# A change to a kernel

A Trainium2 kernel in raw Bass. Each change is traced through the code before it is run; then its result is given, and at the end why.

## The inputs

From the reference program:

~~~python
kernel_name = 'mk_adj_ffn_d1_adj_r2_bff4db'
_drawn_inputs = setup_inputs
def setup_inputs(seed: int=0):
    np.random.seed(seed)
    _w = jnp.asarray
    def _rec_inputs():
        import jax
        import jax.numpy as jnp
        _gk = jax.random.key(seed)
        x = -0.0002928 + 1 * jax.random.normal(jax.random.fold_in(_gk, 1), (64, 128, 128), jnp.float32)
        _w = (1.0 + jnp.arange(128, dtype=jnp.float32)) ** (-0.5)
        _w = _w / _w.mean()
        _pij = jnp.clip(0.03125 * _w[:, None] * _w[None, :], 0.0, 1.0)
        _a = jax.random.uniform(jax.random.fold_in(_gk, 2), (64, 128, 128)) < _pij
        adj = _a.astype(jnp.int32)
        return (x, adj)
    x, adj = _rec_inputs()
    def _L0_gnn_setup():
        import jax, jax.numpy as jnp
        import numpy as np
        ALPHA = 0.2
        NEG_BIG = -9000000000000000.0
        key = jax.random.key(seed)
        k1, k2, k3, k4 = jax.random.split(key, 4)
        B, N, Fin, Fout = (8, 1024, 128, 128)
        h = jax.random.normal(k1, (B, N, Fin), dtype=jnp.float32)
        adj = jax.random.randint(k2, (B, N, N), 0, 2, dtype=jnp.int32)
        gain = 1.414
        limW = gain * np.sqrt(6.0 / (Fin + Fout))
        W = jax.random.uniform(k3, (Fin, Fout), dtype=jnp.float32, minval=-limW, maxval=limW)
        lima = gain * np.sqrt(6.0 / (2 * Fout + 1))
        a = jax.random.uniform(k4, (2 * Fout, 1), dtype=jnp.float32, minval=-lima, maxval=lima)
        return {'h': h, 'adj': adj, 'W': W, 'a': a}
    _L0_gnn_all = _L0_gnn_setup()
    _L0_gnn_in = {k: v for k, v in _L0_gnn_all.items() if k in ('W', 'a')}
    del _L0_gnn_all
    def _L0_ffn_setup():
        import jax, jax.numpy as jnp
        import numpy as np
        D_MODEL = 128
        N_EXPERTS = 16
        HIDDEN = 256
        SCALE = 0.02
        key = jax.random.key(seed)
        ks = jax.random.split(key, 5)
        x = jax.random.normal(ks[0], (4, 4096, D_MODEL), dtype=jnp.float32)
        gate_w = jax.random.normal(ks[1], (D_MODEL, N_EXPERTS), dtype=jnp.float32) * SCALE
        gate_b = jnp.zeros((N_EXPERTS,), dtype=jnp.float32)
        w1 = jax.random.normal(ks[2], (N_EXPERTS, D_MODEL, HIDDEN), dtype=jnp.float32) * SCALE
        w2 = jax.random.normal(ks[3], (N_EXPERTS, D_MODEL, HIDDEN), dtype=jnp.float32) * SCALE
        w3 = jax.random.normal(ks[4], (N_EXPERTS, HIDDEN, D_MODEL), dtype=jnp.float32) * SCALE
        return {'x': x, 'gate_w': gate_w, 'gate_b': gate_b, 'w1': w1, 'w2': w2, 'w3': w3}
    _L0_ffn_all = _L0_ffn_setup()
    _L0_ffn_in = {k: v for k, v in _L0_ffn_all.items() if k in ('gate_w', 'gate_b', 'w1', 'w2', 'w3')}
    del _L0_ffn_all
    return {'x': x, 'adj': adj, 'L0_gnn_W': _L0_gnn_in['W'], 'L0_gnn_a': _L0_gnn_in['a'], 'L0_ffn_gate_w': _L0_ffn_in['gate_w'], 'L0_ffn_gate_b': _L0_ffn_in['gate_b'], 'L0_ffn_w1': _L0_ffn_in['w1'], 'L0_ffn_w2': _L0_ffn_in['w2'], 'L0_ffn_w3': _L0_ffn_in['w3']}
def setup_inputs(seed=0):
    import zlib
    import numpy as np
    out = dict(_drawn_inputs(seed))
    spreads = {'L0_ffn_gate_b': (0.0, 0.8)}
    factors = {'L0_ffn_gate_w': 8.0, 'L0_ffn_w1': 8.0, 'L0_ffn_w2': 8.0, 'L0_ffn_w3': 8.0}
    for name, (base, spread) in spreads.items():
        noise = np.random.default_rng([zlib.crc32(name.encode()), seed]).standard_normal(out[name].shape)
        drawn = base * np.exp(spread * noise) if base else spread * noise
        out[name] = jnp.asarray(drawn.astype(out[name].dtype))
    for name, factor in factors.items():
        out[name] = (out[name] * factor).astype(out[name].dtype)
    return out
~~~

## The kernel

This version passes the check below. Parts that the changes do not touch are left out, as marked.

~~~python
from contextlib import ExitStack
import concourse.bass as bass
from concourse import mybir
F32 = mybir.dt.float32
F32R = mybir.dt.float32r
F16 = mybir.dt.float16
BF16 = mybir.dt.bfloat16
I32 = mybir.dt.int32
U32 = mybir.dt.uint32
ALU = mybir.AluOpType
ACT = mybir.ActivationFunctionType
AX_X = mybir.AxisListType.X
P = 128
# ... lines 14 to 16 left out
def gnn_moe_kernel(nc, x, adj, gnn_w, gnn_a, gate_w, gate_b, w1, w2, w3, out):
    B, N, D = x.shape
    E, _, H = w1.shape
    assert N == P and D == P and H == 2 * P and E == 16
    Q = 4
    GROUPS = B // Q
    TOKENS = B * N
# ... lines 24 to 36 stand in the diff
            return ctx.enter_context(nc.sbuf_tensor(name, shape, dt))
        def sem(name):
            return ctx.enter_context(nc.semaphore(name))
        bank = [ctx.enter_context(nc.psum_tensor(f"bank{i}", [P, 512], F32)) for i in range(8)]
        hT_ps, z_ps, wh_ps, pT_ps, o_ps, h2T_ps, logit_ps, rank_ps = bank
        xT_ps, mlp_ps, gT_ps, y_ps = bank[0:2], bank[2:4], bank[4:6], bank[6:8]
        x_all = sb("x_all", [P, B * D], F32)
# ... lines 44 to 46 left out
        w3s = sb("w3s", [P, E * 2 * D], F32)
        ident = sb("ident", [P, P], F32)
        ident_b = sb("ident_b", [P, P], BF16)
        before = sb("before", [P, P], F16)
# ... lines 51 to 60 stand in the diff
        a_col = sb("a_col", [P, 2], F32)
        a_rep = sb("a_rep", [P, 2, P], F32)
# ... lines 63 to 65 left out
        adj_s = sb("adj_s", [P, 2, Q * N], I32)
        mask = sb("mask", [P, 2, Q * N], BF16)
# ... lines 68 to 80 left out
        neg_e = sb("neg_e", [P, Q * N], F32)
        neg_max = sb("neg_max", [P, 2, Q], F32)
        prob = sb("prob", [P, Q * N], F32)
        row_sum = sb("row_sum", [P, 2, Q], F32)
        inv_sum = sb("inv_sum", [P, Q], F32)
        probT = sb("probT", [P, Q * N], F32)
        v1m = sb("v1m", [P, Q * D], F32)
        exp_v = sb("exp_v", [P, Q * D], F32)
        pre = sb("pre", [P, Q * D], F32)
        pay = sb("pay", [P, 2, K, Q, ROW], F32)
        h2T = sb("h2T", [P, Q * N], F32)
# ... lines 92 to 98 stand in the diff
        count = sb("count", [P, E], F16)
# ... lines 100 to 108 stand in the diff
        ntile_i = sb("ntile_i", [P, E], I32)
        ntile_f = sb("ntile_f", [P, E], F32)
# ... lines 111 to 123 stand in the diff
        silu = sb("silu", [P, 2, H], F32)
# ... lines 125 to 133 stand in the diff
        gnn_in = sem("gnn_in")
        gate_in = sem("gate_in")
        adj_in = [sem(f"adj_in{i}") for i in range(2)]
        w12_in = [sem(f"w12_in{i}") for i in range(2)]
        w3_in = sem("w3_in")
        scattered = [[sem(f"scattered{i}_{k}") for k in range(K)] for i in range(2)]
# ... lines 140 to 147 stand in the diff
        gwT_copied = sem("gwT_copied")
        a_spread = sem("a_spread")
# ... lines 150 to 170 left out
        x2_done = sem("x2_done")
        pay0_done = sem("pay0_done")
        pay1_done = sem("pay1_done")
# ... lines 174 to 192 left out
        gap_done = sem("gap_done")
        each_chosen = sem("each_chosen")
        group_n_done = sem("group_n_done")
        rank_of_done = sem("rank_of_done")
        pos_f_done = sem("pos_f_done")
# ... lines 198 to 208 stand in the diff
        mlp_done = sem("mlp_done")
        silu_done = sem("silu_done")
        hid_done = sem("hid_done")
        hidT_done = sem("hidT_done")
# ... lines 213 to 221 stand in the diff
        def wait_apart(eng, *counts):
            counts = [(s, n if isinstance(n, int) else eng.to_reg(n)) for s, n in counts]
            eng.wait_ge(pool_const, 2)
            for s, n in counts:
                wait(eng, s, n)
        def valid(n, end):
            return not isinstance(n, int) or 0 <= n < end
        def iterations(eng, body):
            for it in range(-2, 4):
                body(it, it % 2)
            with eng.Fori(0, (GROUPS - 6) // 2) as trip:
# ... lines 233 to 236 left out
        def tiles(eng, body):
# ... lines 238 to 246 left out
            for j in range(2):
                body(TILES // U, j)
        def tile_at(trip, j, ahead):
            trip, j = trip + (j + ahead) // U, (j + ahead) % U
            return trip * U + j, trip, j
        def slot_sent(g, slot):
            return 8 * Q * (g - slot)
        def cols(t, g, n=Q * D):
            return t[:, bass.ds(g * n, n)]
        def fill_up(eng, first, end):
            ends = [eng.alloc_register(f"end{e}") for e in range(first, end)]
            eng.wait_ge(end_done, 1)
# ... lines 259 to 265 stand in the diff
            x_v = x.rearrange("b n f -> n b f")
            adj_v = adj.rearrange("b n m -> n b m")
            def load_x(g):
                sp.dma_start(x_all[:, g * Q * D:(g + 1) * Q * D].rearrange("p (q f) -> p q f", q=Q),
                             x_v[:, g * Q:(g + 1) * Q, :]).then_inc(x_in[sum(g >= n for n in X_STARTS[1:])], 16)
            def load_weights(e, slot):
                wait(sp, w12_lo_done, e - 1)
                for w, column in ((w1, 0), (w2, H)):
                    sp.dma_start(w12[:, slot, column:column + H],
                                 w[bass.ds(e, 1), :, :].rearrange("e d h -> (e d) h")).then_inc(w12_in[slot], 16)
                sp.dma_start(w3s[:, bass.ds(e * (2 * D), 2 * D)].rearrange("p (c d) -> p c d", c=2),
                             w3[bass.ds(e, 1), :, :].rearrange("e (c p) d -> p (e c) d", c=2)).then_inc(w3_in, 16)
            def load_adj(g, slot):
                wait(sp, mask_done, g - 1)
                sp.dma_start(adj_s[:, slot, :].rearrange("p (q m) -> p q m", q=Q),
                             adj_v[:, bass.ds(g * Q, Q), :]).then_inc(adj_in[slot], 16)
            load_x(0)
            sp.dma_start(gw[:, :], gnn_w).then_inc(gnn_in, 16)
            sp.dma_start(a_col[:, :], gnn_a.rearrange("(k f) o -> f (k o)", k=2),
                         allow_slow_non_contiguous=True).then_inc(gnn_in, 16)
            load_adj(0, 0)
            load_x(1)
            load_adj(1, 1)
            sp.dma_start(gate_ws[:, :], gate_w).then_inc(gate_in, 16)
            for q in range(Q):
# ... lines 291 to 341 stand in the diff
            nc.gpsimd.affine_select(out=ident[:, :], in_=ident[:, :], compare_op=ALU.not_equal, fill=1.0,
                                    base=0, pattern=[[-1, P]], channel_multiplier=1)
            nc.gpsimd.affine_select(out=before[:, :], in_=before[:, :], compare_op=ALU.is_gt, fill=0.0,
# ... lines 345 to 358 stand in the diff
                            out=rows_dram, out_offset=bass.IndirectOffsetOnAxis(
                                ap=pos[:, slot, k, q:q + 1].bitcast(U32), axis=0),
                            in_=pay[:, slot, k, q, :], in_offset=None,
                        ).then_inc(scattered[slot][k], 16)
# ... lines 363 to 384 stand in the diff
            pe.wait_ge(gnn_in, 32)
            nc.tensor.transpose(hT_ps[:, 0:P], gw[:, :], ident[:, :]).then_inc(gwT_done, 1)
# ... lines 387 to 392 left out
            def body(it, s):
                g = it
                if valid(g, GROUPS):
                    pe.wait_ge(h_done, g + 1)
                    wait(pe, hT_copied, g)
# ... lines 398 to 401 left out
                if valid(g, GROUPS):
                    pe.wait_ge(pT_copied, g + 1)
                    pe.wait_ge(wh_copied, g + 1)
                    wait(pe, v_done, g)
# ... lines 406 to 410 left out
                if valid(g, GROUPS):
                    pe.wait_ge(pay0_done, g + 1)
                    wait(pe, h2T_copied, g)
# ... lines 414 to 417 left out
                if valid(g, GROUPS):
                    pe.wait_ge(hT_copied, g + 1)
                    wait(pe, e_done, g)
# ... lines 421 to 423 left out
                if valid(g, GROUPS):
                    pe.wait_ge(prob_done, g + 1)
                    wait(pe, pT_copied, g)
# ... lines 427 to 438 left out
                if valid(g, GROUPS):
# ... lines 440 to 442 left out
                    wait(pe, logit_copied, g)
# ... lines 444 to 450 left out
                if valid(g, GROUPS):
                    wait(pe, wh_copied, g)
# ... lines 453 to 457 left out
                if valid(g, GROUPS):
                    pe.wait_ge(chosen_done, g + 1)
                    wait(pe, count_done, g)
                    wait(pe, rank_of_done, g)
                    nc.tensor.matmul(rank_ps[:, 0:Q * E], before[:, :], chosen_h[:, :, :], start=True, stop=False,
                                     skip_group_check=True)
                    nc.tensor.matmul(rank_ps[:, 0:Q * E], ones_h[:, :], count[:, :].unsqueeze(1).to_broadcast([P, Q, E]),
# ... lines 465 to 468 left out
                    last.then_inc(rank_done, 1)
            iterations(pe, body)
# ... lines 471 to 480 stand in the diff
            expert_reg = [pe.alloc_register(f"expert{j}") for j in range(U)]
            expert = {}
            def load_expert(trip, j):
                pe.reg_load(expert_reg[j], table_e[j:j + 1, bass.ds(trip, 1)])
            def read_expert(j):
                expert[j] = pe.snap(expert_reg[j], min_val=0, max_val=E - 1)
            load_expert(0, 0)
            def tile(trip, j):
                n, tr, m = tile_at(trip, j, 2)
                if valid(n, TILES):
                    pe.wait_ge(rows_in[m], tr * 16 + 16)
                    nc.tensor.transpose(xT_ps[m % 2][:, 0:P], rows[:, m, 0:D], ident[:, :]).then_inc(xT_done, 1)
                n, tr, m = tile_at(trip, j, -2)
                if valid(n, TILES):
# ... lines 495 to 498 left out
                    wait(pe, y_copied, n - 1)
# ... lines 500 to 503 left out
                n, tr, m = tile_at(trip, j, -1)
# ... lines 505 to 510 left out
                n, tr, m = tile_at(trip, j, 1)
# ... lines 512 to 519 left out
                n, tr, m = tile_at(trip, j, 2)
# ... lines 521 to 524 left out
        def _(act):
            nc.scalar.preload_act_table_set("natural_log_exp_and_others")
            act.wait_ge(gwT_done, 1)
            nc.scalar.activation(gwT[:, :], hT_ps[:, 0:P], ACT.Copy).then_inc(gwT_copied, 1)
            act.wait_ge(wa_done, 1)
            nc.scalar.activation(wa_rep[:, :, :], z_ps[:, 0:2 * P], ACT.Copy).then_inc(wa_copied, 1)
            def body(it, s):
                g = it
                if valid(g, GROUPS):
                    act.wait_ge(hT_done, g + 1)
                    wait(act, wh_done, g)
                    nc.scalar.activation(hT[:, :], hT_ps[:, :], ACT.Copy).then_inc(hT_copied, 1)
                g = it - 1
                if valid(g, GROUPS):
                    act.wait_ge(e_done, g + 1)
                    wait(act, pT_done, g)
# ... lines 541 to 546 left out
                if valid(g, GROUPS):
                    act.wait_ge(v_done, g + 1)
                    wait(act, x2_done, g)
                    nc.scalar.activation(exp_v[:, :], v1m[:, :], ACT.Exp, bias=ones_e[:, 0:1]).then_inc(exp_done, 1)
                g = it - 3
                if valid(g, GROUPS):
                    act.wait_ge(h2T_done, g + 1)
                    wait(act, logit_done, g)
                    nc.scalar.activation(h2T[:, :], h2T_ps[:, :], ACT.Copy).then_inc(h2T_copied, 1)
                g = it + 1
                if valid(g, GROUPS):
                    wait_apart(act, (rstd_done, g + 1),
                               (hT_done, g))
                    for q in range(Q):
                        last = nc.scalar.activation(h[:, q * D:(q + 1) * D], x_all[:, bass.ds(g * (Q * D) + q * D, D)],
                                                    ACT.Identity, bias=shift[:, Q + q:Q + q + 1],
                                                    scale=rstd[:, Q + q:Q + q + 1])
                    last.then_inc(h_done, 1)
                g = it - 1
                if valid(g, GROUPS):
                    act.wait_ge(pT_done, g + 1)
                    wait(act, o_done, g)
                    nc.scalar.activation(probT[:, :], pT_ps[:, :], ACT.Copy).then_inc(pT_copied, 1)
                g = it
                if valid(g, GROUPS):
                    act.wait_ge(z_done, g + 1)
                    wait(act, e_done, g)
                    nc.scalar.activation(relu_z[:, :], z_ps[:, :], ACT.Relu, scale=1 / ALPHA - 1).then_inc(relu_done, 1)
                if valid(it + 2, GROUPS) or valid(it - 2, GROUPS):
# ... lines 576 to 578 left out
                    nc.scalar.activation(rs0[:, :], lnv[:, :], ACT.Exp, scale=-0.5).then_inc(rs_done, 1)
                e = it - 1
                if valid(e, E):
                    wait_apart(act, (w12_in[1 - s], (e - (1 - s)) * 16 + 32))
                    nc.scalar.activation(w12_split[:, bass.ds(e * W, 2 * H)], w12[:, 1 - s, :], ACT.Copy).then_inc(w12_hi_done, 1)
                g = it
                if valid(g, GROUPS):
# ... lines 586 to 591 stand in the diff
                    if not isinstance(g, int) or g >= 2:
                        counts += [(scattered[s][0], slot_sent(g, s))]
                    wait_apart(act, *counts)
                    for q in range(Q):
                        last = nc.scalar.activation(pay[:, s, 0, q, 0:D], x_all[:, bass.ds(g * (Q * D) + q * D, D)],
# ... lines 597 to 604 stand in the diff
                n, tr, m = tile_at(trip, j, 0)
                if valid(n, TILES):
                    act.wait_ge(mlp_done, n + 1)
                    wait(act, hid_done, n - 1)
                    nc.scalar.activation(silu[:, m % 2, :], mlp_ps[m % 2][:, 0:H], ACT.Silu).then_inc(silu_done, 1)
                n, tr, m = tile_at(trip, j, 2)
                if valid(n, TILES):
                    act.wait_ge(xT_done, n + 1)
                    wait(act, mlp_done, n - 1)
                    nc.scalar.activation(xT_hi[:, m % 2, :], xT_ps[m % 2][:, 0:P], ACT.Copy).then_inc(xT_hi_done, 1)
# ... lines 615 to 637 stand in the diff
            dve.wait_ge(gnn_in, 32)
            for k in range(2):
                last = nc.vector.tensor_copy(a_rep[:, k, :], a_col[:, k:k + 1].to_broadcast([P, P]))
            last.then_inc(a_spread, 1)
            def body(it, s):
                newton = valid(it + 2, GROUPS) or valid(it - 2, GROUPS)
                g = it - 2
                if valid(g, GROUPS):
                    xg = cols(x_all, g)
                    dve.wait_ge(prob_done, g + 1)
                    nc.vector.reciprocal(inv_sum[:, :], row_sum[:, s, :]).then_inc(inv_done, 1)
                    dve.wait_ge(o_done, g + 1)
                    dve.wait_ge(inv_done, g + 1)
                    wait(dve, exp_done, g)
                    nc.vector.tensor_tensor(v1m[:, :].rearrange("p (q d) -> p q d", q=Q),
                                            o_ps[:, :].rearrange("p (q d) -> p q d", q=Q),
                                            inv_sum[:, :].unsqueeze(2).to_broadcast([P, Q, D]),
                                            ALU.mult).then_inc(v_done, 1)
                m = it + 1
                if valid(m, GROUPS):
                    dve.wait_ge(adj_in[1 - s], (m - (1 - s)) * 8 + 16)
                    wait(dve, z_done, m - 1)
                    nc.vector.tensor_scalar(mask[:, 1 - s, :], adj_s[:, 1 - s, :], 0, NEG_BIG, ALU.is_le, ALU.mult)\
                        .then_inc(mask_done, 1)
                if valid(g, GROUPS):
                    dve.wait_ge(v_done, g + 1)
                    nc.vector.scalar_tensor_tensor(pre[:, :], v1m[:, :], -1.0, xg, ALU.max, ALU.add).then_inc(pre_done, 1)
                g = it - 3
                if valid(g, GROUPS):
                    counts = [(pay0_done, g + 1)]
                    if not isinstance(g, int) or g >= 2:
# ... lines 669 to 675 stand in the diff
                    dve.wait_ge(exp_done, g + 1)
                    dve.wait_ge(pre_done, g + 1)
                    nc.vector.scalar_tensor_tensor(xg, exp_v[:, :], 1.0, pre[:, :], ALU.min, ALU.add)\
                        .then_inc(x2_done, 1)
                n = it + 2
                if valid(n, GROUPS):
                    for part, start in enumerate(X_STARTS):
                        if isinstance(n, int) and n == start:
# ... lines 684 to 688 left out
                if valid(g, GROUPS):
                    wait_apart(dve, (x2_done, g + 1))
# ... lines 691 to 707 left out
                if valid(g, GROUPS):
                    dve.wait_ge(logit_done, g + 1)
                    nc.vector.tensor_copy(logits[:, :, :], logit_ps[:, 0:Q * E]).then_inc(logit_copied, 1)
                    wait_apart(dve, (logit_copied, g + 1))
                    for q in range(Q):
# ... lines 713 to 718 stand in the diff
                if newton:
                    dve.wait_ge(rs_done, it + 3)
                    nc.vector.scalar_tensor_tensor(rs1[:, :], mv[:, :, 1], EPS, rs0[:, :], ALU.add, ALU.mult)\
                        .then_inc(rs1_done, 1)
                if valid(g, GROUPS):
                    dve.wait_ge(top_i_done, g + 1)
                    nc.vector.tensor_tensor(
                        chosen[:, :, :, :],
                        expert_no[:, :].unsqueeze(1).unsqueeze(1).to_broadcast([P, K, Q, E]),
                        top_i[:, :, 0:K].rearrange("p q k -> p k q").unsqueeze(3).to_broadcast([P, K, Q, E]),
                        ALU.is_equal).then_inc(each_chosen, 1)
                if newton:
# ... lines 731 to 739 stand in the diff
                    if valid(it + 1, GROUPS):
                        wait(dve, h_done, it + 2)
                    nc.vector.scalar_tensor_tensor(rstd[:, :], rs2[:, :], 1.5, rs0[:, :], ALU.add, ALU.mult)\
                        .then_inc(r_done, 1)
                if valid(g, GROUPS):
                    dve.wait_ge(each_chosen, g + 1)
                    wait(dve, rank_done, g)
                    nc.vector.tensor_tensor(chosen_h[:, :, :], chosen[:, 0, :, :], chosen[:, 1, :, :], ALU.add)\
                        .then_inc(chosen_done, 1)
                if newton:
                    dve.wait_ge(r_done, it + 3)
                    nc.vector.scalar_tensor_tensor(shift[:, :], mv[:, :, 0], -1.0, rstd[:, :], ALU.mult, ALU.mult)\
                        .then_inc(rstd_done, 1)
                if valid(g, GROUPS):
# ... lines 754 to 759 stand in the diff
                               (prob_done, g))
                    for q in range(Q):
                        last = nc.vector.tensor_tensor_reduce(
# ... lines 763 to 768 stand in the diff
                    nc.vector.tensor_tensor(w12_split[:, bass.ds(e * W + 2 * H, 2 * H)], w12[:, 1 - s, :],
                                            w12_split[:, bass.ds(e * W, 2 * H)].bitcast(F32),
                                            ALU.subtract).then_inc(w12_lo_done, 1)
                g = it - 3
                if valid(g, GROUPS):
                    dve.wait_ge(rank_done, g + 1)
                    nc.vector.tensor_tensor(
                        rank_of[:, :, :, :],
                        rank_ps[:, 0:Q * E].rearrange("p (q e) -> p q e", q=Q).unsqueeze(1).to_broadcast([P, K, Q, E]),
# ... lines 778 to 783 stand in the diff
                    nc.vector.tensor_copy(pos[:, 1 - s, :, :], pos_f[:, :, :]).then_inc(pos_done, 1)
            iterations(dve, body)
            dve.wait_ge(total_done, 1)
            nc.vector.tensor_copy(end_i[:, :], rank_ps[:, 0:E]).then_inc(end_done, 1)
            nc.vector.scalar_tensor_tensor(cnt_i[:, :], rank_ps[:, 0:E], float(P - 1), region_no[:, :],
                                           ALU.add, ALU.subtract).then_inc(tab_step, 1)
            dve.wait_ge(tab_step, 1)
            nc.vector.tensor_scalar(ntile_i[:, :], cnt_i[:, :], 7, None, ALU.arith_shift_right).then_inc(tab_step, 1)
            dve.wait_ge(tab_step, 2)
            nc.vector.tensor_copy(ntile_f[:, :], ntile_i[:, :]).then_inc(tab_step, 1)
            dve.wait_ge(tab_step, 3)
            nc.vector.tensor_tensor_scan(last_tile[:, :], ones_e[:, :], ntile_f[:, :], 0.0, ALU.mult, ALU.add)
# ... lines 796 to 825 stand in the diff
                    dve.wait_ge(silu_done, n + 1)
                    wait(dve, hidT_done, n - 1)
                    nc.vector.tensor_tensor(hid[:, m % 2, :], silu[:, m % 2, :], mlp_ps[m % 2][:, H:2 * H], ALU.mult)\
                        .then_inc(hid_done, 1)
                n, tr, m = tile_at(trip, j, -1)
                if valid(n, TILES):
                    dve.wait_ge(hidT_done, n + 1)
                    wait(dve, y_done, n - 1)
                    nc.vector.tensor_copy(hidT[:, m % 2, :], gT_ps[m % 2][:, 0:H]).then_inc(hidT_copied, 1)
                n, tr, m = tile_at(trip, j, 2)
                if valid(n, TILES):
                    dve.wait_ge(xT_hi_done, n + 1)
# ... lines 838 to 864 stand in the diff
    import concourse.bacc as bacc
    from concourse.bass_utils import run_bass_kernel_spmd
    nc = bacc.Bacc("TRN2", target_bir_lowering=False, num_devices=1)
    arrays, args = {}, []
    for name in _INS:
        a = np.ascontiguousarray(inputs[name])
# ... lines 871 to 877 stand in the diff
~~~

## The check

Each version is built for the chip and then run in the instruction-level simulator with its race detector on. The run must end, and the outputs must be finite and agree with the reference within bounds. A version can fail by a data race, a semaphore race, a deadlock, NaN or inf, wrong values, a read of memory that it has not written, or a refusal by the build. The simulator fills memory that was never written with NaN and refuses most reads of bytes that still belong to an earlier tile.

## Change 1, to the kernel above

~~~diff
--- before.py
+++ after.py
@@ -24,13 +24,17 @@
     K = 2
     REGION = TOKENS + P
     assert REGION % P == 0
-    NOWHERE = K * TOKENS
     ROW = D + 4
     U = 16
     TILES = -(-(K * TOKENS // P + E - 1) // U) * U
     COUNT_BASE = REGION // P
-    rows_dram = nc.dram_tensor("dispatched_rows", [E * REGION + P, ROW], F32).ap()
-    result_dram = nc.dram_tensor("expert_results", [K * TOKENS, D], F32).ap()
+    TRIPS = TILES // U
+    FLIGHT = 4
+    AHEAD = U - FLIGHT
+    DUMPS = U * P
+    rows_dram = nc.dram_tensor("dispatched_rows", [E * REGION + DUMPS, ROW], F32).ap()
+    assert tuple(out.shape) == (TOKENS + DUMPS, D)
+    assert U >= TILES - K * TOKENS // P
     ctx = ExitStack()
     with ctx:
         def sb(name, shape, dt):
@@ -51,10 +55,9 @@
         ones_h = sb("ones_h", [P, P], F16)
         ones_row = sb("ones_row", [1, P], F32)
         expert_no = sb("expert_no", [P, E], F32)
-        dest_all = sb("dest_all", [P, K, B], I32)
+        token_no = sb("token_no", [P, B], I32)
         eps_col = sb("eps_col", [P, 1], F32)
-        zero_rows = sb("zero_rows", [P, ROW], F32)
-        tile_no = sb("tile_no", [P, U], F32)
+        tile_no = sb("tile_no", [U, TRIPS], F32)
         region_no = sb("region_no", [P, E], F32)
         gw = sb("gw", [P, D], F32)
         gwT = sb("gwT", [P, D], F32)
@@ -92,7 +95,7 @@
         logits = sb("logits", [P, Q, E], F32)
         top = sb("top", [P, Q, 8], F32)
         top_i = sb("top_i", [P, Q, 8], U32)
-        gap = sb("gap", [P, B], F32)
+        gap = sb("gap", [P, Q], F32)
         chosen = sb("chosen", [P, K, Q, E], F32)
         chosen_h = sb("chosen_h", [P, Q, E], F16)
         group_n = sb("group_n", [P, E], F32)
@@ -100,9 +103,8 @@
         rank_of = sb("rank_of", [P, K, Q, E], F32)
         pos_f = sb("pos_f", [P, K, Q], F32)
         pos = sb("pos", [P, 2, K, Q], I32)
-        gate = sb("gate", [P, K, B], F32)
-        exp_gap = sb("exp_gap", [P, B], F32)
-        gden = sb("gden", [P, B], F32)
+        exp_gap = sb("exp_gap", [P, Q], F32)
+        gden = sb("gden", [P, Q], F32)
         end_f = sb("end_f", [P, E], F32)
         end_i = sb("end_i", [P, E], I32)
         cnt_i = sb("cnt_i", [P, E], I32)
@@ -111,13 +113,17 @@
         ones_e = sb("ones_e", [P, E], F32)
         last_tile = sb("last_tile", [P, E], F32)
         skip = sb("skip", [P, E], F32)
-        passed = sb("passed", [P, U, E], F32)
-        passed_skip = sb("passed_skip", [P, U, E], F32)
-        tab = sb("tab", [P, 2, U], F32)
-        tab2 = sb("tab2", [P, 2, U], F32)
-        tab3 = sb("tab3", [P, 2, U], F32)
-        table_e = sb("table_e", [U, P], I32)
-        table_r = sb("table_r", [U, P], I32)
+        first_tile = sb("first_tile", [P, E], F32)
+        passed = sb("passed", [U, TRIPS, E], F32)
+        passed_skip = sb("passed_skip", [U, TRIPS, E], F32)
+        begins = sb("begins", [U, TRIPS, E], F32)
+        n_passed = sb("n_passed", [U, TRIPS], F32)
+        skipped = sb("skipped", [U, TRIPS], F32)
+        begun = sb("begun", [U, TRIPS], F32)
+        row_f = sb("row_f", [U, TRIPS], F32)
+        table_e = sb("table_e", [U, TRIPS], I32)
+        table_r = sb("table_r", [U, TRIPS], I32)
+        table_d = sb("table_d", [U, TRIPS], I32)
         rows = sb("rows", [P, U, ROW], F32)
         xT_hi = sb("xT_hi", [P, 2, P], F32R)
         xT_lo = sb("xT_lo", [P, 2, P], F32R)
@@ -125,9 +131,6 @@
         hid = sb("hid", [P, 2, H], F32)
         hidT = sb("hidT", [P, 2, H], F32)
         y = sb("y", [P, U, D], F32)
-        S = 4
-        assert S * K * Q * D == E * 2 * D
-        res = w3s[:, :].rearrange("p (s k n) -> p s k n", s=S, k=K)
         X_STARTS = [0, 1, 3]
         X_COUNTS = [1, 2, GROUPS - 3]
         x_in = [sem(f"x_in{i}") for i in range(3)]
@@ -140,8 +143,8 @@
         filled = sem("filled")
         rows_in = [sem(f"rows_in{i}") for i in range(U)]
         y_out = [sem(f"y_out{i}") for i in range(U)]
-        res_in = [[sem(f"res_in{i}_{k}") for k in range(K)] for i in range(S)]
-        out_done = sem("out_done")
+        x2_out = sem("x2_out")
+        go = sem("go")
         pool_const = sem("pool_const")
         dve_const = sem("dve_const")
         gwT_done = sem("gwT_done")
@@ -198,11 +201,12 @@
         total_done = sem("total_done")
         end_done = sem("end_done")
         tab_step = sem("tab_step")
-        tab_done = sem("tab_done")
-        gate_step = sem("gate_step")
-        tabT_done = sem("tabT_done")
         table_done = sem("table_done")
+        drains_done = sem("drains_done")
         gap_exp = sem("gap_exp")
+        gden_done = sem("gden_done")
+        gate0_done = sem("gate0_done")
+        gate1_done = sem("gate1_done")
         xT_done = sem("xT_done")
         xT_hi_done = sem("xT_hi_done")
         xT_lo_done = sem("xT_lo_done")
@@ -213,9 +217,6 @@
         hidT_copied = sem("hidT_copied")
         y_done = sem("y_done")
         y_copied = sem("y_copied")
-        gated = [sem(f"gated{k}") for k in range(K)]
-        first_added = sem("first_added")
-        sum_done = sem("sum_done")
         def wait(eng, s, value):
             if not isinstance(value, int) or value > 0:
                 eng.wait_ge(s, value)
@@ -259,7 +260,7 @@
             eng.reg_load(ends, end_i[0:1, first:end])
             for reg in ends:
                 row = eng.snap(reg, donate=True, min_val=0, max_val=E * REGION - P)
-                eng.dma_start(rows_dram[bass.ds(row, P), :], zero_rows[:, :]).then_inc(filled, 16)
+                eng.dma_start(rows_dram[bass.ds(row, P), :], rows[:, U - 1, :]).then_inc(filled, 16)
         block = ctx.enter_context(nc.Block())
         @block.sync
         def _(sp):
@@ -291,51 +292,73 @@
                 sp.dma_start(bias_row[:, q, :], gate_b.rearrange("(a e) -> a e", a=1)).then_inc(gate_in, 16)
             for g in range(2, GROUPS):
                 load_x(g)
+            out_v = out[0:TOKENS, :].rearrange("(b n) f -> n b f", n=N)
+            def store_x2(g):
+                sp.wait_ge(x2_done, g + 1)
+                sp.dma_start(out_v[:, g * Q:(g + 1) * Q, :],
+                             x_all[:, g * Q * D:(g + 1) * Q * D].rearrange("p (q f) -> p q f", q=Q)).then_inc(x2_out, 16)
             assert E == GROUPS
             load_weights(0, 0)
-            with sp.Fori(1, GROUPS // 2) as pair:
-                load_adj(pair * 2, 0)
-                load_weights(pair * 2 - 1, 1)
-                load_adj(pair * 2 + 1, 1)
-                load_weights(pair * 2, 0)
+            for m in range(2, GROUPS):
+                load_adj(m, m % 2)
+                load_weights(m - 1, (m - 1) % 2)
+                if m >= 5:
+                    store_x2(m - 5)
             load_weights(E - 1, 1)
             sp.wait_ge(pool_const, 1)
             sp.wait_ge(dve_const, 1)
-            sp.dma_start(rows_dram[E * REGION:E * REGION + P, :], zero_rows[:, :]).then_inc(filled, 16)
+            sp.dma_start(rows_dram[E * REGION:, :].rearrange("(j p) c -> p j c", p=P), rows[:, :, :]).then_inc(filled, 16)
+            for g in range(GROUPS - 5, GROUPS):
+                store_x2(g)
             fill_up(sp, 0, E // 2)
             def first_row(trip, j):
-                return sp.value_load(table_r[j:j + 1, bass.ds(trip, 1)], min_val=0, max_val=E * REGION)
-            def load_rows(first, trip, j):
-                wait(sp, y_out[j], trip * 16)
+                return sp.value_load(table_r[j:j + 1, bass.ds(trip, 1)], min_val=0, max_val=E * REGION + DUMPS - P)
+            def load_rows(trip, j, first):
                 sp.dma_start(rows[:, j, :], rows_dram[bass.ds(first, P), :]).then_inc(rows_in[j], 16)
-            AHEAD = 3
+            EARLY = 3
             sp.wait_ge(table_done, 1)
-            firsts = [first_row(0, j) for j in range(AHEAD)]
+            firsts = [first_row(0, j) for j in range(EARLY)]
             sp.wait_ge(filled, 16 * (E + 1))
             for s in scattered[0] + scattered[1]:
                 sp.wait_ge(s, 16 * Q * GROUPS // 2)
+            for s in y_out:
+                sp.wait_ge(s, 16)
+            for j in range(AHEAD):
+                load_rows(0, j, firsts[j] if j < EARLY else first_row(0, j))
+            sp.wait_ge(x2_out, 16 * GROUPS)
+            sp.wait_ge(drains_done, 1)
+            def landed(trip, j, back):
+                trip, j = trip + (j - back) // U, (j - back) % U
+                return y_out[j], trip * 16 + 32
+            def let_go(trip, j):
+                drain = sp.value_load(table_d[j:j + 1, bass.ds(trip, 1)], min_val=0, max_val=16)
+                counts = []
+                if not isinstance(trip, int) or trip > 0 or j >= FLIGHT:
+                    counts += [landed(trip, j, FLIGHT)]
+                for back in range(FLIGHT - 1, 0, -1):
+                    if not isinstance(trip, int) or trip > 0 or j >= back:
+                        s, count = landed(trip, j, back)
+                        counts += [(s, drain + (count - 16))]
+                wait_apart(sp, *counts)
+                sp.sem_inc(go, 1)
+            def step(trip, j):
+                let_go(trip, j)
+                n, tr, m = tile_at(trip, j, AHEAD)
+                if valid(n, TILES):
+                    load_rows(tr, m, first_row(tr, m))
             for j in range(U):
-                load_rows(firsts[j] if j < AHEAD else first_row(0, j), 0, j)
-            with sp.Fori(1, TILES // U) as trip:
+                step(0, j)
+            with sp.Fori(1, TRIPS - 1) as trip:
                 for j in range(U):
-                    load_rows(first_row(trip, j), trip, j)
+                    step(trip, j)
+            for j in range(U):
+                step(TRIPS - 1, j)
             for s in y_out:
-                sp.wait_ge(s, 16 * TILES // U)
-            res_v = result_dram.rearrange("(k b n) d -> n k b d", k=K, n=N)
-            def load_res(g, s):
-                wait(sp, sum_done, g - S + 1)
-                for k in range(K):
-                    sp.dma_start(res[:, s, k, :].rearrange("p (q d) -> p q d", q=Q),
-                                 res_v[:, k, bass.ds(g * Q, Q), :]).then_inc(res_in[s][k], 16)
-            for s in range(S):
-                load_res(s, s)
-            with sp.Fori(1, GROUPS // S) as trip:
-                for s in range(S):
-                    load_res(trip * S + s, s)
-            sp.wait_ge(out_done, 16 * GROUPS)
+                sp.wait_ge(s, 16 * (TRIPS + 1))
         @block.gpsimd
         def _(pool):
             nc.gpsimd.memset(ident[:, :], 0.0)
+            nc.gpsimd.iota(rows[:, :, D:D + 1].bitcast(I32), [[P, U], [0, 1]], base=TOKENS, channel_multiplier=1)
             nc.gpsimd.memset(ones_h[:, :], 1.0)
             nc.gpsimd.memset(before[:, :], 1.0).then_inc(pool_const, 1)
             pool.wait_ge(pool_const, 1)
@@ -345,14 +368,17 @@
                                     base=0, pattern=[[1, P]], channel_multiplier=-1)
             nc.gpsimd.iota(expert_no[:, :], [[1, E]], base=0, channel_multiplier=0,
                            allow_small_or_imprecise_dtypes=True)
-            nc.gpsimd.iota(tile_no[:, :], [[1, U]], base=0, channel_multiplier=U,
+            nc.gpsimd.iota(tile_no[:, :], [[U, TRIPS]], base=0, channel_multiplier=1,
                            allow_small_or_imprecise_dtypes=True)
-            nc.gpsimd.iota(dest_all[:, :, :], [[TOKENS, K], [N, B]], base=0, channel_multiplier=1)
+            nc.gpsimd.iota(token_no[:, :], [[N, B]], base=0, channel_multiplier=1)
             nc.gpsimd.iota(count[:, :], [[COUNT_BASE, E]], base=0, channel_multiplier=0,
                            allow_small_or_imprecise_dtypes=True).then_inc(pool_const, 1)
+            pool.wait_ge(dve_const, 1)
+            for j in range(U):
+                pool.dma_start(out[TOKENS + j * P:TOKENS + (j + 1) * P, :], rows[:, j, 0:D]).then_inc(y_out[j], 16)
             def scatter(g, slot):
                 wait_apart(pool, (pos_done, g + 1),
-                           (pay1_done, g + 1))
+                           (gate1_done, g + 1))
                 for k in range(K):
                     for q in range(Q):
                         nc.gpsimd.indirect_dma_start(
@@ -363,22 +389,14 @@
             with pool.Fori(0, GROUPS // 2) as pair:
                 scatter(pair * 2, 0)
                 scatter(pair * 2 + 1, 1)
-            def send_y(trip, j):
-                wait_apart(pool, (y_copied, trip * U + (j + 1)))
+            for n in range(TILES):
+                pool.wait_ge(y_copied, n + 1)
+                pool.wait_ge(go, n + 1)
                 nc.gpsimd.indirect_dma_start(
-                    out=result_dram, out_offset=bass.IndirectOffsetOnAxis(
-                        ap=rows[:, j, D:D + 1].bitcast(U32), axis=0),
-                    in_=y[:, j, :], in_offset=None, bounds_check=NOWHERE - 1, oob_is_err=False,
-                ).then_inc(y_out[j], 16)
-            with pool.Fori(0, TILES // U) as trip:
-                for j in range(U):
-                    send_y(trip, j)
-            with pool.Fori(0, GROUPS // S) as trip:
-                for s in range(S):
-                    g = trip * S + s
-                    pool.wait_ge(gated[0], g + 1)
-                    nc.gpsimd.tensor_tensor(cols(x_all, g), cols(x_all, g), res[:, s, 0, :], ALU.add)\
-                        .then_inc(first_added, 1)
+                    out=out, out_offset=bass.IndirectOffsetOnAxis(
+                        ap=rows[:, n % U, D:D + 1].bitcast(U32), axis=0),
+                    in_=y[:, n % U, :], in_offset=None, compute_op=ALU.add,
+                ).then_inc(y_out[n % U], 16)
         @block.tensor
         def _(pe):
             pe.wait_ge(pool_const, 2)
@@ -471,10 +489,6 @@
             pe.wait_ge(count_done, GROUPS)
             pe.wait_ge(pos_done, GROUPS)
             nc.tensor.matmul(rank_ps[:, 0:E], ones_h[:, :], count[:, :], start=True, stop=True).then_inc(total_done, 1)
-            pe.wait_ge(tab_done, 1)
-            for k in range(2):
-                last = nc.tensor.transpose(logit_ps[0:U, k * P:(k + 1) * P], tab3[:, k, :], ident[:, :])
-            last.then_inc(tabT_done, 1)
             pe.wait_ge(table_done, 1)
             pe.wait_ge(w12_lo_done, E)
             pe.wait_ge(w3_in, 16 * E)
@@ -586,6 +600,11 @@
                     act.wait_ge(wh_done, g + 1)
                     wait(act, o_done, g - 1)
                     nc.scalar.activation(wh[:, s, :], wh_ps[:, :], ACT.Copy, bias=-1.0).then_inc(wh_copied, 1)
+                g = it - 3
+                if valid(g, GROUPS):
+                    act.wait_ge(gap_done, g + 1)
+                    wait(act, gate1_done, g)
+                    nc.scalar.activation(exp_gap[:, :], gap[:, :], ACT.Exp).then_inc(gap_exp, 1)
                 g = it - 2
                 if valid(g, GROUPS):
                     counts = [(rstd_done, g + 5)]
@@ -597,8 +616,6 @@
                                                     ACT.Identity, bias=shift[:, q:q + 1], scale=rstd[:, q:q + 1])
                     last.then_inc(pay0_done, 1)
             iterations(act, body)
-            act.wait_ge(gap_done, GROUPS)
-            nc.scalar.activation(exp_gap[:, :], gap[:, :], ACT.Exp).then_inc(gap_exp, 1)
             fill_up(act, E // 2, E)
             nc.scalar.preload_act_table_set("silu_and_others")
             def tile(trip, j):
@@ -615,23 +632,19 @@
                 n, tr, m = tile_at(trip, j, -2)
                 if valid(n, TILES):
                     act.wait_ge(y_done, n + 1)
-                    wait(act, y_out[m], tr * 16)
-                    nc.scalar.activation(y[:, m, :], y_ps[m % 2][:, 0:D], ACT.Copy).then_inc(y_copied, 1)
+                    act.wait_ge(y_out[m], tr * 16 + 16)
+                    nc.scalar.activation(y[:, m, :], y_ps[m % 2][:, 0:D], ACT.Identity,
+                                         scale=rows[:, m, D + 1:D + 2]).then_inc(y_copied, 1)
             tiles(act, tile)
-            out_v = out.rearrange("b n f -> n b f")
-            with act.Fori(0, GROUPS) as g:
-                act.wait_ge(sum_done, g + 1)
-                act.dma_start(out_v[:, bass.ds(g * Q, Q), :],
-                              cols(x_all, g).rearrange("p (q f) -> p q f", q=Q)).then_inc(out_done, 16)
         @block.vector
         def _(dve):
             nc.vector.memset(eps_col[:, :], EPS)
             nc.vector.memset(ones_row[:, :], 1.0)
             nc.vector.memset(ones_e[:, :], 1.0)
             nc.vector.memset(mv[:, :, :], 1.0)
-            nc.vector.memset(pay[:, :, :, :, D + 1:ROW], 0.0)
-            nc.vector.memset(zero_rows[:, 0:D], 0.0)
-            nc.vector.memset(zero_rows[:, D:ROW].bitcast(I32), NOWHERE).then_inc(dve_const, 1)
+            nc.vector.memset(pay[:, :, :, :, D + 2:ROW], 0.0)
+            nc.vector.memset(rows[:, :, D + 1:ROW], 0.0)
+            nc.vector.memset(rows[:, :, 0:D], 0.0).then_inc(dve_const, 1)
             dve.wait_ge(pool_const, 2)
             nc.vector.tensor_copy(ident_b[:, :], ident[:, :])
             nc.vector.tensor_scalar(region_no[:, :], expert_no[:, :], float(REGION), None, ALU.mult)
@@ -669,7 +682,8 @@
                         counts += [(scattered[1 - s][1], slot_sent(g, 1 - s))]
                     wait_apart(dve, *counts)
                     nc.vector.tensor_copy(pay[:, 1 - s, 1, :, 0:D], pay[:, 1 - s, 0, :, 0:D])
-                    nc.vector.tensor_copy(pay[:, 1 - s, :, :, D].bitcast(I32), dest_all[:, :, bass.ds(g * Q, Q)])\
+                    nc.vector.tensor_copy(pay[:, 1 - s, :, :, D].bitcast(I32),
+                                          token_no[:, bass.ds(g * Q, Q)].unsqueeze(1).to_broadcast([P, K, Q]))\
                         .then_inc(pay1_done, 1)
                 g = it - 2
                 if valid(g, GROUPS):
@@ -713,6 +727,8 @@
                         last = nc.vector.max(top[:, q, :], logits[:, q, :])
                     last.then_inc(top_done, 1)
                     wait_apart(dve, (top_done, g + 1))
+                    wait(dve, gap_exp, g)
+                    nc.vector.tensor_tensor(gap[:, :], top[:, :, 1], top[:, :, 0], ALU.subtract).then_inc(gap_done, 1)
                     for q in range(Q):
                         last = nc.vector.max_index(top_i[:, q, :], top[:, q, :], logits[:, q, :])
                     last.then_inc(top_i_done, 1)
@@ -731,9 +747,6 @@
                     dve.wait_ge(rs1_done, it + 3)
                     nc.vector.scalar_tensor_tensor(rs2[:, :], rs1[:, :], -0.5, rs0[:, :], ALU.mult, ALU.mult)\
                         .then_inc(rs2_done, 1)
-                if valid(g, GROUPS):
-                    nc.vector.tensor_tensor(gap[:, bass.ds(g * Q, Q)], top[:, :, 1], top[:, :, 0], ALU.subtract)\
-                        .then_inc(gap_done, 1)
                 if newton:
                     dve.wait_ge(rs2_done, it + 3)
                     wait(dve, pay0_done, it - 2)
@@ -754,6 +767,8 @@
                     dve.wait_ge(chosen_done, g + 1)
                     nc.vector.tensor_reduce(group_n[:, :], chosen_h[:, :, :].rearrange("p q e -> p e q"),
                                             AX_X, ALU.add).then_inc(group_n_done, 1)
+                    dve.wait_ge(gap_exp, g + 1)
+                    nc.vector.tensor_scalar(gden[:, :], exp_gap[:, :], 1.0, None, ALU.add).then_inc(gden_done, 1)
                 g = it
                 if valid(g, GROUPS):
                     wait_apart(dve, (relu_done, g + 1),
@@ -763,6 +778,10 @@
                             neg_e[:, q * N:(q + 1) * N], z_ps[:, q * N:(q + 1) * N], relu_z[:, q * N:(q + 1) * N],
                             -ALPHA, 3.0e38, ALU.add, ALU.min, neg_max[:, s, q:q + 1])
                     last.then_inc(e_done, 1)
+                g = it - 3
+                if valid(g, GROUPS):
+                    dve.wait_ge(gden_done, g + 1)
+                    nc.vector.reciprocal(pay[:, 1 - s, 0, :, D + 1], gden[:, :]).then_inc(gate0_done, 1)
                 e = it - 1
                 if valid(e, E):
                     wait_apart(dve, (w12_hi_done, e + 1))
@@ -778,6 +797,9 @@
                         chosen[:, :, :, :], ALU.mult).then_inc(rank_of_done, 1)
                     dve.wait_ge(group_n_done, g + 1)
                     nc.vector.tensor_tensor(count[:, :], count[:, :], group_n[:, :], ALU.add).then_inc(count_done, 1)
+                    dve.wait_ge(gate0_done, g + 1)
+                    nc.vector.tensor_tensor(pay[:, 1 - s, 1, :, D + 1], exp_gap[:, :], pay[:, 1 - s, 0, :, D + 1],
+                                            ALU.mult).then_inc(gate1_done, 1)
                     dve.wait_ge(rank_of_done, g + 1)
                     nc.vector.tensor_reduce(pos_f[:, :, :], rank_of[:, :, :, :], AX_X, ALU.add).then_inc(pos_f_done, 1)
                     dve.wait_ge(pos_f_done, g + 1)
@@ -796,30 +818,27 @@
             nc.vector.tensor_scalar(skip[:, :], ntile_f[:, :], -float(P), float(REGION), ALU.mult, ALU.add)\
                 .then_inc(tab_step, 1)
             dve.wait_ge(tab_step, 4)
-            nc.vector.tensor_tensor(passed[:, :, :], tile_no[:, :].unsqueeze(2).to_broadcast([P, U, E]),
-                                    last_tile[:, :].unsqueeze(1).to_broadcast([P, U, E]), ALU.is_ge)\
-                .then_inc(tab_step, 1)
+            def per_expert(t):
+                return t[0:U, :].unsqueeze(1).to_broadcast([U, TRIPS, E])
+            tile_b = tile_no[:, :].unsqueeze(2).to_broadcast([U, TRIPS, E])
+            nc.vector.tensor_tensor(passed[:, :, :], tile_b, per_expert(last_tile), ALU.is_ge).then_inc(tab_step, 1)
+            nc.vector.tensor_tensor(first_tile[:, :], last_tile[:, :], ntile_f[:, :], ALU.subtract)
             dve.wait_ge(tab_step, 5)
-            nc.vector.tensor_tensor(passed_skip[:, :, :], passed[:, :, :],
-                                    skip[:, :].unsqueeze(1).to_broadcast([P, U, E]), ALU.mult)
-            nc.vector.tensor_reduce(tab[:, 0, :], passed[:, :, :], AX_X, ALU.add).then_inc(tab_step, 1)
+            nc.vector.tensor_tensor(passed_skip[:, :, :], passed[:, :, :], per_expert(skip), ALU.mult)
+            nc.vector.tensor_reduce(n_passed[:, :], passed[:, :, :], AX_X, ALU.add).then_inc(tab_step, 1)
             dve.wait_ge(tab_step, 6)
-            nc.vector.tensor_reduce(tab[:, 1, :], passed_skip[:, :, :], AX_X, ALU.add)
-            nc.vector.tensor_scalar(tab3[:, 0, :], tab[:, 0, :], float(E - 1), None, ALU.min).then_inc(tab_step, 1)
+            nc.vector.tensor_reduce(skipped[:, :], passed_skip[:, :, :], AX_X, ALU.add).then_inc(tab_step, 1)
+            nc.vector.tensor_scalar(table_e[:, :], n_passed[:, :], float(E - 1), None, ALU.min)
             dve.wait_ge(tab_step, 7)
-            nc.vector.scalar_tensor_tensor(tab2[:, 1, :], tile_no[:, :], float(P), tab[:, 1, :], ALU.mult, ALU.add)\
+            nc.vector.scalar_tensor_tensor(row_f[:, :], tile_no[:, :], float(P), skipped[:, :], ALU.mult, ALU.add)\
                 .then_inc(tab_step, 1)
             dve.wait_ge(tab_step, 8)
-            nc.vector.tensor_scalar(tab3[:, 1, :], tab2[:, 1, :], float(E * REGION), None, ALU.min).then_inc(tab_done, 1)
-            dve.wait_ge(tabT_done, 1)
-            nc.vector.tensor_copy(table_e[:, :], logit_ps[0:U, 0:P])
-            nc.vector.tensor_copy(table_r[:, :], logit_ps[0:U, P:2 * P]).then_inc(table_done, 1)
-            dve.wait_ge(gap_exp, 1)
-            nc.vector.tensor_scalar(gden[:, :], exp_gap[:, :], 1.0, None, ALU.add).then_inc(gate_step, 1)
-            dve.wait_ge(gate_step, 1)
-            nc.vector.reciprocal(gate[:, 0, :], gden[:, :]).then_inc(gate_step, 1)
-            dve.wait_ge(gate_step, 2)
-            nc.vector.tensor_tensor(gate[:, 1, :], exp_gap[:, :], gate[:, 0, :], ALU.mult).then_inc(gate_step, 1)
+            nc.vector.tensor_copy(table_r[:, :], row_f[:, :]).then_inc(table_done, 1)
+            nc.vector.tensor_tensor(begins[:, :, :], tile_b, per_expert(first_tile), ALU.is_equal).then_inc(tab_step, 1)
+            dve.wait_ge(tab_step, 9)
+            nc.vector.tensor_reduce(begun[:, :], begins[:, :, :], AX_X, ALU.max).then_inc(tab_step, 1)
+            dve.wait_ge(tab_step, 10)
+            nc.vector.tensor_scalar(table_d[:, :], begun[:, :], 16.0, None, ALU.mult).then_inc(drains_done, 1)
             def tile(trip, j):
                 n, tr, m = tile_at(trip, j, 0)
                 if valid(n, TILES):
@@ -838,27 +857,6 @@
                     nc.vector.tensor_tensor(xT_lo[:, m % 2, :], xT_ps[m % 2][:, 0:P], xT_hi[:, m % 2, :].bitcast(F32),
                                             ALU.subtract).then_inc(xT_lo_done, 1)
             tiles(dve, tile)
-            dve.wait_ge(gate_step, 3)
-            def gate_result(trip, s, k):
-                dve.wait_ge(res_in[s][k], trip * 16 + 16)
-                r = res[:, s, k, :].rearrange("p (q d) -> p q d", q=Q)
-                nc.vector.tensor_tensor(r, r, gate[:, k, bass.ds((trip * S + s) * Q, Q)].unsqueeze(2).to_broadcast([P, Q, D]),
-                                        ALU.mult).then_inc(gated[k], 1)
-            def add_second(g, s):
-                dve.wait_ge(first_added, g + 1)
-                dve.wait_ge(gated[1], g + 1)
-                nc.vector.tensor_tensor(cols(x_all, g), cols(x_all, g), res[:, s, 1, :], ALU.add).then_inc(sum_done, 1)
-            for s in range(S):
-                gate_result(0, s, 0)
-                if s > 0:
-                    add_second(s - 1, s - 1)
-                gate_result(0, s, 1)
-            with dve.Fori(1, GROUPS // S) as trip:
-                for s in range(S):
-                    gate_result(trip, s, 0)
-                    add_second(trip * S + (s - 1), (s - 1) % S)
-                    gate_result(trip, s, 1)
-            add_second(GROUPS - 1, S - 1)
 _INS = ["x", "adj", "L0_gnn_W", "L0_gnn_a", "L0_ffn_gate_w", "L0_ffn_gate_b", "L0_ffn_w1", "L0_ffn_w2", "L0_ffn_w3"]
 def kernel(**inputs):
     import numpy as np
@@ -871,7 +869,7 @@
         arrays[f"in_{name}"] = a
         args.append(nc.dram_tensor(f"in_{name}", a.shape, mybir.dt.from_np(a.dtype), kind="ExternalInput").ap())
     x = arrays["in_x"]
-    args.append(nc.dram_tensor("out", x.shape, mybir.dt.from_np(x.dtype), kind="ExternalOutput").ap())
+    args.append(nc.dram_tensor("out", (x.shape[0] * x.shape[1] + 16 * P, x.shape[2]), mybir.dt.from_np(x.dtype), kind="ExternalOutput").ap())
     gnn_moe_kernel(nc, *args)
     r = run_bass_kernel_spmd(nc, [arrays], core_ids=[0])
-    return r.results[0]["out"]
+    return r.results[0]["out"][:x.shape[0] * x.shape[1]].reshape(x.shape)
~~~

### Trace

1. The hunks, in order.
 - Setup: `NOWHERE` and `result_dram` go. `TRIPS`, `FLIGHT=4`, `AHEAD=12` and `DUMPS=2048` come. `rows_dram` and `out` get 2048 extra rows.
 - Buffers: `dest_all`, `zero_rows`, `gate` and `tab*` go, along with `res`, the view inside `w3s`. `token_no`, `first_tile`, `begins`, `table_d` and others come. `gap`, `exp_gap` and `gden` shrink to `[P, Q]`, and the tables become `[U, TRIPS]`.
 - Semaphores: `res_in`, `out_done`, `gated` and others go. `x2_out`, `go`, `drains_done` and `gden_done`/`gate0_done`/`gate1_done` come.
 - `fill_up` reads `rows[:, U-1, :]`.
 - SP: unrolled loads with `store_x2`, then `let_go` and `step`.
 - Pool: iota into `rows`, clearing DMAs into `out`, and an accumulating scatter with 144 sends.
 - PE: the table transposes go.
 - ACT: `exp_gap` moves inside the loop, and `y` is scaled by the gate.
 - DVE: gates are computed in the loop, tables are built directly, and the final sums go.
 - Host: `out` is enlarged and the result is sliced.

2. Sizes. TOKENS = 8192, K*TOKENS/P = 128, and 128+15 = 143 rounds up to TILES = 144, so TRIPS = 9. TILES-128 = 16 satisfies the assert. The output has 64*128+16*128 = 10240 rows, which matches. The buffer changes remove more SBUF than they add.

3. First writes of `rows`. Column D comes from the Pool iota and columns D+1 onward and 0:D from two DVE memsets. The bytes are disjoint, so no order between the engines is needed. SP waits for `pool_const` 1, which sits on a later Pool instruction than the iota. It also waits for `dve_const` 1, which sits on the last memset. ACT's `fill_up` waits for `end_done`; DVE signals that after its own memsets and after `dve.wait_ge(pool_const, 2)`. Pool's clearing DMAs read only 0:D, after `dve_const`. Every reader is covered.

4. Is a slot overwritten while those DMAs still read it? SP waits for `filled` 16*17: one dump store plus 16 end fills. It then waits for every `y_out` at 16 before the first `load_rows`. This closes it.

5. SP order against the main loop. For m=5 the sequence is `load_adj(5)`, `load_weights(4)`, `store_x2(0)`. The store waits for `x2_done` 1, produced in iteration 2. The next load, adj 6, is used in iteration 5. In general, store m-5 needs iteration m-3 while the following load serves iteration m. `x_all` groups are final after `x2_done`, and later printed uses only read them. Neither a cycle nor a race appears.

6. In-loop gates, iteration it, g=it-3, slot 1-s. `gap` is written after `top_done` and after `wait(dve, gap_exp, g)`. ACT reads it after `gap_done` g+1 and waits for `gate1_done` g before overwriting `exp_gap`. `gden` waits for `gap_exp` g+1, the reciprocal waits for `gden_done`, and the multiply waits for `gate0_done`. Both directions are guarded.

7. Can DVE's wait for `gap_exp` close a cycle? ACT reaches it after h(it+1), relu(it), `rs0`, w12 part it-1 and `wh`(it). h(it+1) needs `rstd_done` it+2, produced in the previous iteration. `rs0` depends on DVE work ahead of the Newton steps. `wh`(it) needs `wh_done`, and the PE's wh section precedes the rank matmul that waits for `chosen_done`. DVE has already issued chosen in any case. The PE's printed waits before it (`v_done` g, `e_done` g, `logit_copied` g) concern groups already handled or DVE work ahead of `gden`. The weights for it-1 need `w12_lo_done` it-2, from iteration it-1. The printed waits leave no cycle; the bodies between them are partly left out.

8. Payload reuse. Are the gate columns written while a scatter two groups back still reads them? For k=1, DVE waited for `scattered[1 - s][1]` in the same iteration. For k=0, DVE waited for `pay0_done` g+1, and ACT signals that only after waiting for `scattered[s][0]`. Pool now waits for `gate1_done`, later on DVE's queue than the `pay1_done` copy, so dropping that wait loses nothing. DVE's FIFO plus completion increments cover the earlier writes.

9. Tables. Tile 0 is partition 0, column 0; tile 17 is partition 1, column 1, since iota is 16*trip+j. `n_passed` is read after `tab_step` 6, `skipped` after 7, `row_f` after 8, `begins` after 9 and `begun` after 10. `first_tile` is issued before increments 6 to 8 and read after the wait for 8. PE reads `table_e`, written before the instruction that signals `table_done`. SP reads `table_d` after `drains_done`.
   Does PE index column 9 of the narrowed `table_e`? The lines calling `load_expert` ahead, and the peeling in `tiles`, are left out, so this cannot be decided here.

10. Tiles past the last expert. The row is n*128 + E*REGION - 128*total = E*REGION + (n-total)*128. With total at least 128, n-total is at most 15, so the largest row is E*REGION+1920, equal to `E * REGION + DUMPS - P`. Destinations are TOKENS+(n-total)*128+p, all inside `out`. Fill rows use block 15. A surplus tile uses block 15 only when total = 128, and then every expert count is a multiple of 128 and no fill row is read. Destinations within a tile are unique.

11. Overlapping accumulates. The Trainium skill's DMA page states that nothing holds the bytes between an accumulate's read and its write, so overlapping ones need a semaphore wait. A token occurs once per expert, so only tiles of different experts collide. For n=20, `landed(1,4,4)` gives `y_out[0]`, 48: 16 for clearing, 32 for tiles 0 and 16. Tile 16 has landed. If tile 20 begins an expert, `drain` = 16 and the waits for 17, 18 and 19 also become 48. If 19 began it, 19's own go already waited for 16, 17 and 18, and Pool sends in order. With `drain` = 0 the waits are 32, the previous trip's landing. For j=0 in trip 1, back=1 gives slot 15, trip 0, count 32, correct. Tile 0 adds no count.

12. Partial DMA increments. Could one `y_out` mix two sends in flight? ACT waits for `y_out[m]` at tr*16+16 before refilling `y`, and Pool waits for `y_copied`. Each slot therefore has one send in flight, and every wait is a multiple of 16.

13. Slot reuse and progress. `step` n loads tile n+12 into the slot of n-4, just waited for. In trip 0, j=0..3 load slots 12..15, still free of tiles. In the last trip (8), j=3 loads tile 143 and j=4 gives 144, rejected by `valid`. Tiles up to n+11 are loaded when go n is pending, while PE needs about n+4. Final waits are 16*(9+1) = 160, matching one clear plus nine sends. Go n never waits for send n.

14. Base values. `out` rows are stored from x2, and SP waits for `x2_out` 256 before the first `go`. Pool waits for `go`, so each add lands on x2. `token_no` = b*128+p matches the layout of `out_v`. Gates are 1/(1+e) and e/(1+e). Padding has gate 0 and zero data, so it adds 0.

15. Operand legality. Accumulation is issued from GpSimd, as the DMA page requires. ACT reads `rows[:, m, D + 1:D + 2]` as a [P,1] scale; `y_done` implies PE already waited for `rows_in`. Identity appears in every shipped activation set as filler by the ScalarE page's account of cheap functions (copy, identity).

16. Weighing. No certain fault was found. The riskiest new access is the overlapping read-modify-write of `out` by up to four sends, closed by `counts += [(s, drain + (count - 16))]` together with the distance-4 wait. Residual doubt rests on the unprinted `load_expert` guard and on how the race detector views concurrent indirect accumulates. The forecast is that the version passes.

Verdict before the run: it passes the check (chance of passing: 80 in 100).

### Result

The version passed the check. It also gave the right result on a Trainium2 chip.

## Why change 1 passed

A near version failed with a data race:

~~~text
RaceCondition: Single-core race (core 0)
READ(out) without proper synchronization with prior op WRITE(out) that updates y_out9 to 160, but this READ only waited on y_out9 >= 144. Both are SDMA packets (numbered per (queue, engine) ring, over the whole run, in the order their producers registered them): prior is packet #281 on SWDGE queue 0 (qPoolDynamic) engine 4; current is packet #282 on SWDGE queue 0 (qPoolDynamic) engine 0: different SDMA engines of one queue, and nothing but a waited semaphore orders packets across engines. Remedy: wait the earlier DMA's semaphore before issuing the later one, or keep every packet of one destina [cut]
[cut]
~~~

From that version to this one (the hunks that bear on the fault; 4 others are left out):

~~~diff
--- before.py
+++ after.py
@@ -32,6 +32,8 @@
     FLIGHT = 4
     AHEAD = U - FLIGHT
-    rows_dram = nc.dram_tensor("dispatched_rows", [E * REGION + P, ROW], F32).ap()
-    assert tuple(out.shape) == (TOKENS + P, D)
+    DUMPS = U * P
+    rows_dram = nc.dram_tensor("dispatched_rows", [E * REGION + DUMPS, ROW], F32).ap()
+    assert tuple(out.shape) == (TOKENS + DUMPS, D)
+    assert U >= TILES - K * TOKENS // P
     ctx = ExitStack()
     with ctx:
@@ -260,5 +261,5 @@
             for reg in ends:
                 row = eng.snap(reg, donate=True, min_val=0, max_val=E * REGION - P)
-                eng.dma_start(rows_dram[bass.ds(row, P), :], zero_rows[:, :]).then_inc(filled, 16)
+                eng.dma_start(rows_dram[bass.ds(row, P), :], rows[:, U - 1, :]).then_inc(filled, 16)
         block = ctx.enter_context(nc.Block())
         @block.sync
@@ -307,10 +308,10 @@
             sp.wait_ge(pool_const, 1)
             sp.wait_ge(dve_const, 1)
-            sp.dma_start(rows_dram[E * REGION:E * REGION + P, :], zero_rows[:, :]).then_inc(filled, 16)
+            sp.dma_start(rows_dram[E * REGION:, :].rearrange("(j p) c -> p j c", p=P), rows[:, :, :]).then_inc(filled, 16)
             for g in range(GROUPS - 5, GROUPS):
                 store_x2(g)
             fill_up(sp, 0, E // 2)
             def first_row(trip, j):
-                return sp.value_load(table_r[j:j + 1, bass.ds(trip, 1)], min_val=0, max_val=E * REGION)
+                return sp.value_load(table_r[j:j + 1, bass.ds(trip, 1)], min_val=0, max_val=E * REGION + DUMPS - P)
             def load_rows(trip, j, first):
                 sp.dma_start(rows[:, j, :], rows_dram[bass.ds(first, P), :]).then_inc(rows_in[j], 16)
@@ -356,4 +359,5 @@
         def _(pool):
             nc.gpsimd.memset(ident[:, :], 0.0)
+            nc.gpsimd.iota(rows[:, :, D:D + 1].bitcast(I32), [[P, U], [0, 1]], base=TOKENS, channel_multiplier=1)
             nc.gpsimd.memset(ones_h[:, :], 1.0)
             nc.gpsimd.memset(before[:, :], 1.0).then_inc(pool_const, 1)
@@ -368,11 +372,9 @@
                            allow_small_or_imprecise_dtypes=True)
             nc.gpsimd.iota(token_no[:, :], [[N, B]], base=0, channel_multiplier=1)
-            nc.gpsimd.iota(zero_rows[:, D:ROW].bitcast(I32), [[0, ROW - D]], base=TOKENS, channel_multiplier=1)
             nc.gpsimd.iota(count[:, :], [[COUNT_BASE, E]], base=0, channel_multiplier=0,
                            allow_small_or_imprecise_dtypes=True).then_inc(pool_const, 1)
             pool.wait_ge(dve_const, 1)
             for j in range(U):
-                own = slice(j * P // U, (j + 1) * P // U)
-                pool.dma_start(out[TOKENS + own.start:TOKENS + own.stop, :], zero_rows[own, 0:D]).then_inc(y_out[j], 16)
+                pool.dma_start(out[TOKENS + j * P:TOKENS + (j + 1) * P, :], rows[:, j, 0:D]).then_inc(y_out[j], 16)
             def scatter(g, slot):
                 wait_apart(pool, (pos_done, g + 1),
@@ -831,5 +834,5 @@
                 .then_inc(tab_step, 1)
             dve.wait_ge(tab_step, 8)
-            nc.vector.tensor_scalar(table_r[:, :], row_f[:, :], float(E * REGION), None, ALU.min).then_inc(table_done, 1)
+            nc.vector.tensor_copy(table_r[:, :], row_f[:, :]).then_inc(table_done, 1)
             nc.vector.tensor_tensor(begins[:, :, :], tile_b, per_expert(first_tile), ALU.is_equal).then_inc(tab_step, 1)
             dve.wait_ge(tab_step, 9)
@@ -867,5 +870,5 @@
         args.append(nc.dram_tensor(f"in_{name}", a.shape, mybir.dt.from_np(a.dtype), kind="ExternalInput").ap())
     x = arrays["in_x"]
-    args.append(nc.dram_tensor("out", (x.shape[0] * x.shape[1] + P, x.shape[2]), mybir.dt.from_np(x.dtype), kind="ExternalOutput").ap())
+    args.append(nc.dram_tensor("out", (x.shape[0] * x.shape[1] + 16 * P, x.shape[2]), mybir.dt.from_np(x.dtype), kind="ExternalOutput").ap())
     gnn_moe_kernel(nc, *args)
     r = run_bass_kernel_spmd(nc, [arrays], core_ids=[0])
~~~

The easiest break is two unfinished accumulating sends hitting the same rows of `out`. With `drain` 0, `let_go` demands only the fourth-previous send, so four may be in flight. That is safe only if their destinations differ.

Within one expert tokens are distinct, and `table_d` drains at each expert's first tile. Surplus tiles hold no expert's rows and get no drain (except the first one, if the last expert is empty), so they need distinct destinations. The unclamped `nc.vector.tensor_copy(table_r[:, :], row_f[:, :])` sends surplus tile i to dump block i. The iota with `[[P, U], [0, 1]]` and `base=TOKENS` gives each block 128 destinations of its own. Fills use block 15, which a surplus tile reaches only if the experts' tiles total 128, and then no fill row is dispatched.

The near version clamped `table_r` to `float(E * REGION)` and had one dump block, so surplus tiles and fills all targeted TOKENS+p. The message fits: `y_out9` reaches 160 with tile 8*16+9 = 137. A later tile with `drain` 0 waits for 8*16+32-16 = 144. The current packet is likely from one of tiles 138 to 140. The message gives the ordering rule: only a waited semaphore orders packets across engines. The Trainium skill's DMA page adds that overlapping accumulates can lose writes. The near version's dump rows are sliced off on the host; harm on a chip was not run.

The trace in hindsight. The forecast was right. Steps 10 and 11 decided it together: separate dump blocks, with block 15 reached only when total is 128, and the drain at each expert boundary.

Step 7 is false in one detail: "`w12_lo_done` it-2, from iteration it-1". The count it-2 is reached by expert it-3, handled in iteration it-2. The argument survives, since that is earlier still.

Step 9 left the `load_expert` guard open and step 7 rested partly on left-out PE bodies. The pass settles both for the checker, and the chip run gave the right result. It also settles step 16's doubt about how the race detector treats concurrent indirect accumulates to disjoint rows.

To carry over. When accumulating scatters are allowed to overlap, list the destinations of padding and surplus tiles as well as the real ones. Any two such sends that can be in flight together need disjoint rows, or a waited semaphore or an explicit Pool drain between them.
